# A change to a kernel

A Trainium2 kernel in raw Bass. Each change is traced through the code before it is run; then its result is given, and at the end why.

## The inputs

The reference program's inputs, by name, type and shape:

~~~text
x: float32 [2, 2048, 640]
ctx_2048: float32 [2, 154, 1024]
fside_Bx4x4_0: float32 [2, 4, 4]
L0_xattn_w_q: float32 [640, 640]
L0_xattn_w_k: float32 [1024, 640]
L0_xattn_w_v: float32 [1024, 640]
L0_xattn_w_k_ip: float32 [1024, 640]
L0_xattn_w_v_ip: float32 [1024, 640]
L0_xattn_w_out: float32 [640, 640]
L0_xattn_b_out: float32 [640]
~~~

## The kernel

This version passes the check below.

~~~python
from contextlib import ExitStack
import numpy as np
import concourse.bass as bass
from concourse import mybir
F32 = mybir.dt.float32
F32R = mybir.dt.float32r
BF16 = mybir.dt.bfloat16
F16 = mybir.dt.float16
ALU = mybir.AluOpType
ACT = mybir.ActivationFunctionType
AX_X = mybir.AxisListType.X
P = 128
BATCHES, SEQ, D = 2, 2048, 640
CTX, CTX_D = 154, 1024
HEADS, DH = 20, 32
IP = 8
DUMMIES = 4
TEXT = CTX - IP
REM = TEXT - P
TAIL = REM + IP
NEG = -10000.0
SCALE = float(np.float32(1.0) / np.sqrt(np.float32(DH)))
KC = D // P
CC = CTX_D // P
GROUPS = HEADS // 4
QB = 256
QT = QB // P
BLOCKS = BATCHES * SEQ // QB
PER_BATCH = BLOCKS // BATCHES
VW = DH + 1
V_PARTS = 3
VB = VW + DH
VALUES = VB + DH
P_SLOTS = 3
HALF = D // 2
ROW_MASK, ROW_MAX = 96, 104
STACK = 120
GRID_W, GRID_H = 64, 32
SET_A, SET_B = (0, 1, 2), (3, 4)
FRONT, BACK, NEXT = "front", "back", "next"
STEPS = [
    (BACK, "AUX", 0), (BACK, "S", 3, 0), (FRONT, "Q", 0), (BACK, "S", 3, 1), (FRONT, "Q", 1), (BACK, "S", 4, 0),
    (BACK, "ST", 0, 0), (BACK, "ST", 0, 1), (BACK, "S", 4, 1), (FRONT, "Q", 2), (BACK, "ST", 0, 2), (BACK, "ST", 1, 0),
    (BACK, "AUX", 1), (BACK, "ST", 1, 1), (FRONT, "Q", 3), (BACK, "PV", 0, 0), (BACK, "ST", 1, 2), (BACK, "ST", 2, 0),
    (BACK, "PV", 0, 1), (BACK, "ST", 2, 1), (BACK, "PV", 1, 0), (BACK, "ST", 2, 2), (BACK, "ST", 3, 0),
    (BACK, "PV", 1, 1), (BACK, "ST", 3, 1), (BACK, "PV", 2, 0), (BACK, "ST", 3, 2), (BACK, "PV", 2, 1),
    (BACK, "ST", 4, 0), (FRONT, "Q", 4), (BACK, "ST", 4, 1), (BACK, "ST", 4, 2), (BACK, "PV", 3, 0), (BACK, "PV", 3, 1),
    (NEXT, "X", 0), (BACK, "PV", 4, 0), (BACK, "PV", 4, 1), (FRONT, "S", 0, 0), (BACK, "AT", 0, 0), (BACK, "AT", 0, 1),
    (NEXT, "X", 1), (NEXT, "X", 2), (FRONT, "S", 0, 1), (BACK, "AT", 1, 0), (BACK, "AT", 1, 1), (BACK, "O", 0, 0),
    (FRONT, "S", 1, 0), (BACK, "O", 0, 1), (FRONT, "S", 1, 1), (BACK, "O", 1, 0), (FRONT, "S", 2, 0), (FRONT, "S", 2, 1),
    (BACK, "O", 1, 1),
]
X_CHUNKS = ((0, 2), (2, 4), (4, 5))
NX = len(X_CHUNKS)
AT_CHUNKS = ((0, 4), (4, 5))
V_UNITS = [(keys, c0, c1) for keys in ("ip", "rest", "batch 0", "batch 1") for c0, c1 in ((0, 512), (512, D))]
V_PLACES = {("X", 0): (0, 1), ("S", 1, 0): (2, 3), ("S", 2, 0): (4, 5), None: (6, 7)}
W_O_PLACE = ("S", 2, 0)
COUNTS = {0: (0, 3), 1: (3, 4), 3: (4, 7), 4: (7, 8)}
GENERAL = {"X": 1, "AUX": 1, "Q": 1}
SCORES = {"S": 2}
def uses(stage, table):
    return sum(table.get(s[1], 0) for s in STEPS if s[0] == stage)
GEN_F, GEN_B, GEN_N = (uses(stage, GENERAL) for stage in (FRONT, BACK, NEXT))
SC_F, SC_B = uses(FRONT, SCORES), uses(BACK, SCORES)
GEN_ALL = GEN_F + GEN_B + GEN_N
class Iteration:
    def __init__(self, t, stages, front_batch, back_batch):
        self.t, self.stages = t, stages
        self.front, self.back, self.next = (stage in stages for stage in (FRONT, BACK, NEXT))
        self.batch = {FRONT: front_batch, BACK: back_batch, NEXT: None}
        if isinstance(t, int) and t == 0:
            self.gen0, self.sc0 = GEN_N, 0
        else:
            self.gen0, self.sc0 = t * GEN_ALL + (GEN_N - GEN_B), t * (SC_F + SC_B) - SC_B
            if isinstance(t, int) and t == BLOCKS:
                self.gen0 -= GEN_N
        self.parity = (self.gen0 if isinstance(t, int) else GEN_N - GEN_B) % 2
    def steps(self, late=None):
        gen = sc = 0
        steps = []
        for stage, kind, *args in STEPS:
            if stage in self.stages:
                steps.append((stage, kind, args, gen, sc))
                gen += GENERAL.get(kind, 0)
                sc += SCORES.get(kind, 0)
        if late:
            places = [i + 0.5 + late[1] if step[1] == late[0] else i for i, step in enumerate(steps)]
            steps = [steps[i] for i in sorted(range(len(steps)), key=lambda i: places[i])]
        return steps
    def gen_after(self, kind, *args, use=0):
        for _, k, a, gen, _ in self.steps():
            if k == kind and tuple(a) == args:
                return self.gen0 + gen + use + 1
def iterations(engine, body):
    body(Iteration(0, (FRONT, NEXT), 0, 0))
    with engine.Fori(1, PER_BATCH) as t:
        body(Iteration(t, (FRONT, BACK, NEXT), 0, 0))
    body(Iteration(PER_BATCH, (FRONT, BACK, NEXT), 1, 0))
    with engine.Fori(PER_BATCH + 1, BLOCKS - 1) as t:
        body(Iteration(t, (FRONT, BACK, NEXT), 1, 1))
    body(Iteration(BLOCKS - 1, (FRONT, BACK), 1, 1))
    body(Iteration(BLOCKS, (BACK,), 1, 1))
def attention_kernel(nc, x, ctx, boxes, wq, wk, wv, wk_ip, wv_ip, wo, b_out,
                     c_ident, c_grid, c_rows, c_ones, c_pick, out):
    x_rows = x.rearrange("b s d -> (b s) d")
    out_rows = out.rearrange("b s d -> (b s) d")
    mask_dram = nc.dram_tensor("mask_scratch", (IP, BATCHES * SEQ), F32, kind="Internal").ap()
    with ExitStack() as stack:
        def sb(name, shape, dt=F32, where=stack):
            return where.enter_context(nc.sbuf_tensor(name, shape, dt))
        def sem(name):
            return stack.enter_context(nc.semaphore(name))
        ident = sb("ident", [P, P])
        with ExitStack() as setup:
            wq_raw, wo_raw = sb("wq_raw", [P, KC, D], where=setup), sb("wo_raw", [P, 2 * KC, D], where=setup)
        wq_lo = sb("wq_lo", [P, KC, D], F32R)
        wo_both = sb("wo_both", [P, 2 * KC, D], F32R)
        wo_hi, wo_lo = wo_both[:, 0:KC, :], wo_both[:, KC:2 * KC, :]
        wq_hi = sb("wq_hi", [P, KC, D], F32R)
        k_stack = [sb(f"k_stack{b}", [P, HEADS, CTX], F32R) for b in range(BATCHES)]
        k_tail = [sb(f"k_tail{b}", [P, HEADS, P], F32R) for b in range(BATCHES)]
        v_main = [sb(f"v_main{b}", [P, HEADS, VALUES], BF16) for b in range(BATCHES)]
        v_tail = [sb(f"v_tail{b}", [P, GROUPS, 8 * VW]) for b in range(BATCHES)]
        max_cols = [80, 16 * len(SET_B)]
        max_parts = [sb("max_parts_a", [P, QT, max_cols[0]], F32R), sb("max_parts_b", [P, QT, max_cols[1]], F32R)]
        neg_max = sb("neg_max", [P, QT, GROUPS, 8])
        x_in = sb("x_in", [P, QT, D])
        with ExitStack() as setup:
            ctx_main = sb("ctx_main", [P, BATCHES, CTX_D], where=setup)
            ctx_rest = sb("ctx_rest", [P, CTX_D], where=setup)
            mask = sb("mask", [IP, SEQ], where=setup)
            w_k_ip = sb("w_k_ip", [P, CC, D], where=setup)
            w_kv = sb("w_kv", [P, CC, D], where=setup)
            ctx_t = sb("ctx_t", [P, CC, BATCHES * CTX], where=setup)
            rest_t = sb("rest_t", [P, CC, BATCHES * TAIL], where=setup)
            small = sb("small", [16, 256], where=setup)
            pick = sb("pick", [16, BATCHES * IP], BF16, setup)
            with ExitStack() as first:
                row_raw = sb("row_raw", [STACK - ROW_MASK, 4 * CTX], where=first)
                row_consts = sb("row_consts", [STACK - ROW_MASK, 4 * CTX], F32R, first)
            v_rest = sb("v_rest", [BATCHES * REM, D], where=setup)
            v_rest_ip = sb("v_rest_ip", [BATCHES * IP, D], where=setup)
            v_left = sb("v_left", [P, 512], where=setup)
        w_v_ip = wo_raw[:, 0:CC, :]
        inside = wo_raw[0:9, CC:2 * KC, :].bitcast(BF16).rearrange("p a b -> p (a b)")[:, 0:SEQ]
        k_hi, k_lo = (k_tail[i][:].rearrange("p h k -> p (h k)")[:, 0:GROUPS * BATCHES * CTX]
                      .rearrange("p (g b k) -> p g b k", g=GROUPS, b=BATCHES) for i in range(2))
        xt_hi, xt_lo = sb("xt_hi", [P, KC, QB], F32R), sb("xt_lo", [P, KC, QB], F32R)
        q_hi, q_lo = sb("q_hi", [P, GROUPS, QB], F32R), sb("q_lo", [P, GROUPS, QB], F32R)
        q_stack = sb("q_stack", [P, HEADS, QB], F32R)
        aux_rows = [sb("aux_a", [16 * len(SET_A), QB], F32R), sb("aux_b", [16 * len(SET_B), QB], F32R)]
        p_lo = sb("p_lo", [P, P_SLOTS, 4, QB], F16)
        with ExitStack() as turns:
            at_hi_0, at_lo_0 = (sb(f"at_{part}_0", [P, QT, 4 * P], F32R, turns) for part in ("hi", "lo"))
            at_hi_1, at_lo_1 = (sb(f"at_{part}_1", [P, QT, P], F32R, turns) for part in ("hi", "lo"))
            at_hi, at_lo = (at_hi_0, at_hi_1), (at_lo_0, at_lo_1)
        p_whole = sb("p_whole", [P, 2, 2, QB])
        p_hi = sb("p_hi", [P, P_SLOTS, 4, QB], F16)
        p_tail = sb("p_tail", [P, P_SLOTS, QB])
        inv_den = sb("inv_den", [P, QT, 8])
        o_parts = sb("o_parts", [P, QT, 12, DH])
        attn = sb("attn", [P, QT, D])
        bias = sb("bias", [P, D])
        x_res = sb("x_res", [P, QT, D])
        out_sb = sb("out_sb", [P, QT, D])
        psum = stack.enter_context(nc.psum_tensor("psum", [P, 8 * 512], F32))
        bank = [psum[:, 512 * i:512 * (i + 1)] for i in range(8)]
        general, scores, product, scores_t = bank[0:2], bank[2:4], bank[4:6], bank[6:8]
        product_1 = [psum[:, 512 * (4 + qt):512 * (4 + qt) + 8 * VB].rearrange("p (e d) -> p e d", d=VB)[:, :, 0:VW]
                     for qt in range(QT)]
        product_2 = [bank[4 + qt][:, 0:4 * VB].rearrange("p (e d) -> p e d", d=VB)[:, :, VW:VB] for qt in range(QT)]
        s_ident, s_ctx, s_grid, s_rows = sem("ident_in"), sem("ctx_in"), sem("grid_in"), sem("stack_rows_in")
        s_ones_row = sem("ones_row_filled")
        s_row_raw, s_row_consts = sem("row_consts_in"), sem("row_consts_ready")
        s_wk = [sem(f"wk_in{g}") for g in range(GROUPS)]
        s_wv, s_wv_ip, s_wq, s_wo = sem("wv_in"), sem("wv_ip_in"), sem("wq_in"), sem("wo_in")
        s_ones, s_bias, s_fill, s_ktail_zero = sem("ones_in"), sem("bias_in"), sem("filled"), sem("k_tail_zero")
        s_ctx_tr, s_ctx_t, s_ctx_t_act = sem("ctx_transposed"), sem("ctx_t_ready"), sem("ctx_t_ready_act")
        s_kp, s_khi, s_klo = sem("k_product"), sem("k_hi_ready"), sem("k_lo_ready")
        s_kst = [sem(f"k_stack{b}_in") for b in range(BATCHES)]
        s_vp, s_vc, s_vt, s_ktail = sem("v_product"), sem("v_copied"), sem("v_tail_in"), sem("k_tail_ready")
        s_vsplit = sem("v_split")
        s_wsplit_hi, s_wsplit = sem("w_hi_ready"), sem("w_lo_ready")
        s_msk, s_cnt, s_mval = sem("mask_chain"), sem("mask_counts"), sem("mask_values")
        x_loaded, xt_ready, xh_done = sem("x_loaded"), sem("x_transposed"), sem("xt_hi_ready")
        gen_freed = sem("general_bank_freed")
        q_ready, qh_done = sem("q_product"), sem("q_hi_ready")
        stack_in = [sem("stack_a_in"), sem("stack_b_in")]
        s_ready, s_freed = sem("scores_ready"), sem("maxima_taken")
        split_hi, split_done = sem("max_hi_ready"), [sem("max_a_split"), sem("max_b_split")]
        aux_ready, aux_in = sem("maxima_transposed"), [sem("aux_a_in"), sem("aux_b_in")]
        norm_first = sem("first_part_normalised")
        p_split, att_half = sem("p_lo_ready"), sem("attn_half_ready")
        st_ready, exp_done = sem("scores_t_ready"), sem("exp_done")
        pv_ready, recip_done, norm_done, att_done = sem("pv_ready"), sem("recip_done"), sem("normalised"), sem("attn_ready")
        at_ready, ah_done, al_done = ([sem(f"{name}_{u}") for u in range(2)]
                                      for name in ("attn_transposed", "at_hi_ready", "at_lo_ready"))
        o_ready, out_done = sem("out_product"), sem("out_ready")
        stored = sem("dram_stored")
        xr_loaded, xr_ready = sem("x_res_loaded"), sem("x_res_biased")
        STACK_PARTS = ((0, "hi"), (32, "lo"), (64, "hi"))
        K_PARTS = ((0, k_hi), (32, k_hi), (64, k_lo))
        N_STACK_DMAS = 4 * len(STACK_PARTS) + 1
        def k_bank(g):
            return bank[5 + g % 3]
        def v_bank(n):
            return bank[4 + n % 4]
        def column_group(w, g):
            return w.rearrange("(c p) n -> p c n", p=P)[:, :, P * g:P * (g + 1)]
        block = stack.enter_context(nc.Block())
        @block.sync
        def _(sp):
            sp.dma_start(ctx_main[:], ctx[:, 0:P, :].rearrange("b p c -> p b c")).then_inc(s_ctx, 16)
            sp.dma_start(ident[:], c_ident).then_inc(s_ident, 16)
            for b in range(BATCHES):
                sp.dma_start(ctx_rest[REM * b:REM * (b + 1), :], ctx[b, P:TEXT, :]).then_inc(s_ctx, 16)
                o = BATCHES * REM + IP * b
                sp.dma_start(ctx_rest[o:o + IP, :], ctx[b, TEXT:CTX, :]).then_inc(s_ctx, 16)
            sp.dma_start(small[0:8, 0:4], boxes.rearrange("b m c -> (b m) c")).then_inc(s_grid, 16)
            sp.dma_start(small[0:8, 8:8 + GRID_W + GRID_H], c_grid).then_inc(s_grid, 16)
            sp.dma_start(small[0:9, 128:128 + BATCHES * IP], c_pick).then_inc(s_grid, 16)
            sp.dma_start(row_raw[:], c_rows).then_inc(s_row_raw, 16)
            for g in range(GROUPS):
                cols = slice(P * g, P * (g + 1))
                sp.dma_start(w_kv[:, :, cols], column_group(wk, g)).then_inc(s_wk[g], 16)
                sp.dma_start(w_k_ip[:, :, cols], column_group(wk_ip, g)).then_inc(s_wk[g], 16)
            sp.dma_start(wq_raw[:], wq.rearrange("(c p) n -> p c n", p=P)).then_inc(s_wq, 16)
            sp.dma_start(x_in[:], x_rows[0:QB, :].rearrange("(a p) d -> p a d", p=P)).then_inc(x_loaded, 16)
            sp.wait_ge(s_row_consts, 1)
            for b in range(BATCHES):
                sp.dma_start(k_stack[b][ROW_MASK:STACK, :, :].bitcast(F32).rearrange("p (g j) k -> p g (j k)", j=4),
                             row_consts[:].bitcast(F32).unsqueeze(1).to_broadcast([STACK - ROW_MASK, GROUPS, 4 * CTX])
                             ).then_inc(s_rows, 16)
                sp.dma_start(v_tail[b][:], c_ones.unsqueeze(1).to_broadcast([P, GROUPS, 8 * VW])).then_inc(s_ones, 16)
            for g in range(GROUPS):
                sp.wait_ge(s_kp, g + 1)
                sp.dma_start(w_kv[:, :, P * g:P * (g + 1)], column_group(wv, g)).then_inc(s_wv, 16)
                if g in (1, 4):
                    b = 0 if g == 1 else 1
                    sp.wait_ge(s_mval, 4 * (b + 1))
                    sp.dma_start(mask_dram[:, b * SEQ:(b + 1) * SEQ], mask[:]).then_inc(stored, 16)
            sp.dma_start(w_v_ip, wv_ip.rearrange("(c p) n -> p c n", p=P)).then_inc(s_wv_ip, 16)
            def keys_to_stack(b):
                for row, src in K_PARTS:
                    for j in range(4):
                        sp.dma_start(k_stack[b][row:row + DH, j:HEADS:4, :].bitcast(F32),
                                     src[DH * j:DH * (j + 1), :, b, :].bitcast(F32)).then_inc(s_kst[b], 16)
            def rest_of_setup():
                sp.wait_ge(s_vp, 2)
                sp.dma_start(wo_raw[:, KC:2 * KC, :], wo.rearrange("(c p) n -> p c n", p=P)).then_inc(s_wo, 16)
                keys_to_stack(1)
                sp.wait_ge(s_ones, 16 * BATCHES)
                sp.wait_ge(s_vc, 4)
                for b in range(BATCHES):
                    for j in range(4):
                        r = 32 * j
                        sp.dma_start(v_tail[b][r:r + REM, :, VW * j:VW * j + DH],
                                     v_rest[REM * b:REM * (b + 1), :].rearrange("p (g j d) -> p g j d", j=4, d=DH)[:, :, j, :]
                                     ).then_inc(s_vt, 16)
                        sp.dma_start(v_tail[b][r + REM:r + TAIL, :, VW * (4 + j):VW * (4 + j) + DH],
                                     v_rest_ip[IP * b:IP * (b + 1), :].rearrange("p (g j d) -> p g j d", j=4, d=DH)[:, :, j, :]
                                     ).then_inc(s_vt, 16)
                sp.wait_ge(s_vp, len(V_UNITS))
                sp.dma_start(bias[:], b_out.rearrange("(a n) -> a n", a=1).to_broadcast([P, D])).then_inc(s_bias, 16)
            def body(it):
                t = it.t
                for n, groups in enumerate((SET_A, SET_B)):
                    if it.back:
                        sp.wait_ge(gen_freed, it.gen_after("AUX", n))
                        for i, g in enumerate(groups):
                            src = aux_rows[n][16 * i:16 * (i + 1), :].bitcast(F32).unsqueeze(1).to_broadcast([16, 4, QB])
                            sp.dma_start(q_stack[ROW_MAX:STACK, 4 * g:4 * g + 4, :].bitcast(F32), src
                                         ).then_inc(aux_in[n], 16)
                    if n == 0 and it.next:
                        sp.wait_ge(xt_ready, t * NX + NX)
                        sp.dma_start(x_in[:], x_rows[bass.ds(t * QB + QB, QB), :].rearrange("(a p) d -> p a d", p=P)
                                     ).then_inc(x_loaded, 16)
                if it.back:
                    sp.wait_ge(stored, t * 16 * QT)
                    sp.dma_start(x_res[:], x_rows[bass.ds(t * QB - QB, QB), :].rearrange("(a p) d -> p a d", p=P)
                                 ).then_inc(xr_loaded, 16)
                if not it.back:
                    sp.wait_ge(s_klo, 2 * GROUPS)
                    keys_to_stack(0)
                for n, groups in enumerate((SET_A, SET_B)):
                    g0, g1 = groups[0], groups[-1] + 1
                    if it.front:
                        sp.wait_ge(gen_freed, it.gen_after("Q", g1 - 1))
                        if it.back:
                            sp.wait_ge(st_ready, 15 * t - 15 + 3 * g1)
                        for row, part in STACK_PARTS:
                            src = q_hi if part == "hi" else q_lo
                            for j in range(4):
                                sp.dma_start(q_stack[row:row + DH, 4 * g0 + j:4 * g1:4, :].bitcast(F32),
                                             src[DH * j:DH * (j + 1), g0:g1, :].bitcast(F32)).then_inc(stack_in[n], 16)
                        src = mask_dram[:, bass.ds(t * QB, QB)].unsqueeze(1).to_broadcast([IP, 4 * len(groups), QB])
                        sp.dma_start(q_stack[ROW_MASK:ROW_MAX, 4 * g0:4 * g1, :].bitcast(F32), src
                                     ).then_inc(stack_in[n], 16)
                if not it.back:
                    rest_of_setup()
                if it.back:
                    for qt in range(QT):
                        sp.wait_ge(out_done, t * 4 - 4 + 2 * qt + 2)
                        sp.dma_start(out_rows[bass.ds(t * QB - QB + qt * P, P), :], out_sb[:, qt, :]).then_inc(stored, 16)
            iterations(sp, body)
            sp.wait_ge(stored, 16 * (BATCHES + QT * BLOCKS))
        @block.gpsimd
        def _(pool):
            nc.gpsimd.memset(inside, 1.0).then_inc(s_ones_row, 1)
            nc.gpsimd.memset(max_parts[0][:].bitcast(mybir.dt.uint32), 0).then_inc(s_fill, 1)
            for b in range(BATCHES):
                nc.gpsimd.memset(v_main[b][:, :, DH:VW], 1.0).then_inc(s_fill, 1)
            for b in range(BATCHES):
                pool.wait_ge(s_kst[b], 16 * 12)
            for b in range(BATCHES):
                nc.gpsimd.memset(k_tail[b][:].bitcast(mybir.dt.uint32), 0).then_inc(s_ktail_zero, 1)
            pool.wait_ge(s_wsplit_hi, 2)
            nc.gpsimd.tensor_tensor(wo_lo, wo_raw[:, KC:2 * KC, :], wo_hi.bitcast(F32), ALU.subtract).then_inc(s_wsplit, 1)
            pool.wait_ge(s_bias, 16)
            def body(it):
                t = it.t
                for stage, kind, args, gen, sc in it.steps():
                    if kind == "PV":
                        g, qt = args
                        pool.wait_ge(norm_first, t * 10 - 10 + 2 * g + qt + 1)
                        cols = attn[:, qt, P * g:P * (g + 1)].rearrange("p (h d) -> p h d", d=DH)
                        nc.gpsimd.tensor_tensor(cols, o_parts[:, qt, 0:4, :], o_parts[:, qt, 4:8, :], ALU.add
                                                ).then_inc(att_half, 1)
                        pool.wait_ge(att_half, t * 10 - 10 + 2 * g + qt + 1)
                        pool.wait_ge(norm_done, t * 10 - 10 + 2 * g + qt + 1)
                        nc.gpsimd.tensor_tensor(cols, cols, o_parts[:, qt, 8:12, :], ALU.add).then_inc(att_done, 1)
                        if (g, qt) == (GROUPS - 1, QT - 1):
                            pool.wait_ge(xr_loaded, t * 16)
                            nc.gpsimd.tensor_tensor(x_res[:], x_res[:], bias[:].unsqueeze(1).to_broadcast([P, QT, D]),
                                                    ALU.add).then_inc(xr_ready, 1)
            iterations(pool, body)
        @block.scalar
        def _(act):
            for b in range(BATCHES):
                act.wait_ge(s_ctx_tr, 2 * b + 1)
                nc.scalar.activation(ctx_t[:, 0:4, b * TEXT:b * TEXT + P],
                                     bank[2 * b][:].rearrange("p (c k) -> p c k", c=4), ACT.Copy).then_inc(s_ctx_t_act, 1)
            for g in range(GROUPS):
                act.wait_ge(s_kp, g + 1)
                ps = k_bank(g)
                nc.scalar.activation(k_hi[:, g, :, 0:TEXT],
                                     ps[:, 0:BATCHES * TEXT].rearrange("p (b k) -> p b k", b=BATCHES),
                                     ACT.Copy, scale=SCALE).then_inc(s_khi, 1)
                nc.scalar.activation(k_hi[:, g, :, TEXT:CTX],
                                     ps[:, BATCHES * TEXT:BATCHES * CTX].rearrange("p (b k) -> p b k", b=BATCHES),
                                     ACT.Copy, scale=SCALE).then_inc(s_khi, 1)
                if g == 3:
                    act.wait_ge(s_wq, 16)
                    nc.scalar.activation(wq_hi[:], wq_raw[:], ACT.Copy).then_inc(s_wsplit_hi, 1)
            def copy_values(units):
                for n in units:
                    keys, c0, c1 = V_UNITS[n]
                    act.wait_ge(s_vp, n + 1)
                    src = v_bank(n)[:, 0:c1 - c0]
                    if keys in ("ip", "rest"):
                        dst = v_rest_ip if keys == "ip" else v_rest
                        nc.scalar.activation(dst[:, c0:c1], src[0:dst.shape[0], :], ACT.Copy).then_inc(s_vc, 1)
                    else:
                        b = 0 if keys == "batch 0" else 1
                        nc.scalar.activation(v_main[b][:, c0 // DH:c1 // DH, 0:DH], src.rearrange("p (h d) -> p h d", d=DH),
                                             ACT.Copy).then_inc(s_vc, 1)
            def x_high(u, count, ps):
                c0, c1 = X_CHUNKS[u]
                act.wait_ge(xt_ready, count)
                nc.scalar.activation(xt_hi[:, c0:c1, :].rearrange("p c q -> p (c q)"), ps[:, 0:(c1 - c0) * QB], ACT.Copy
                                     ).then_inc(xh_done, 1)
            for u in range(NX):
                x_high(u, u + 1, general[u % 2])
            def body(it):
                t = it.t
                if not it.back:
                    act.wait_ge(s_fill, 1 + BATCHES)
                    act.wait_ge(stored, 16 * BATCHES)
                    act.wait_ge(s_rows, 16 * BATCHES)
                for stage, kind, args, gen, sc in it.steps():
                    bank_a = general[(it.parity + gen) % 2]
                    if not it.back:
                        copy_values(V_PLACES.get((kind, *args), ()))
                        if (kind, *args) == W_O_PLACE:
                            act.wait_ge(s_wo, 16)
                            nc.scalar.activation(wo_hi, wo_raw[:, KC:2 * KC, :], ACT.Copy).then_inc(s_wsplit_hi, 1)
                    if kind == "X":
                        if args[0] == 0:
                            act.wait_ge(q_ready, t * GROUPS + GROUPS)
                        x_high(args[0], t * NX + NX + args[0] + 1, bank_a)
                    if kind == "Q":
                        g = args[0]
                        n = 0 if g in SET_A else 1
                        act.wait_ge(q_ready, t * GROUPS + g + 1)
                        if it.back:
                            act.wait_ge(stack_in[n], t * (16 * N_STACK_DMAS))
                        nc.scalar.activation(q_hi[:, g, :], bank_a[:, 0:QB], ACT.Copy).then_inc(qh_done, 1)
                    if kind == "ST":
                        g, u = args
                        act.wait_ge(st_ready, t * 15 - 15 + 3 * g + u + 1)
                        src = scores_t[(3 * g + u) % 2]
                        if u < 2:
                            if g > 0:
                                act.wait_ge(p_split, t * 10 - 10 + 2 * g + u - 1)
                            nc.scalar.activation(p_whole[:, u, :, :].rearrange("p h q -> p (h q)"), src[:], ACT.Exp)
                            nc.scalar.activation(p_hi[:, -g % P_SLOTS, 2 * u:2 * u + 2, :].rearrange("p h q -> p (h q)"), src[:],
                                                 ACT.Exp).then_inc(exp_done, 1)
                        else:
                            nc.scalar.activation(p_tail[:, -g % P_SLOTS, :], src[:, 0:QB], ACT.Exp).then_inc(exp_done, 1)
                    if kind == "AT":
                        qt, u = args
                        if (qt, u) == (0, 0):
                            act.wait_ge(p_split, t * 10 + 0)
                        act.wait_ge(at_ready[u], t * 2 - 2 + qt + 1)
                        c0, c1 = AT_CHUNKS[u]
                        nc.scalar.activation(at_hi[u][:, qt, :], scores_t[u][:, 0:P * (c1 - c0)], ACT.Copy
                                             ).then_inc(ah_done[u], 1)
                if not it.back:
                    copy_values(V_PLACES[None])
            iterations(act, body)
        @block.vector
        def _(dve):
            box, xs, ys = small[0:8, 0:4], small[0:8, 8:8 + GRID_W], small[0:8, 8 + GRID_W:8 + GRID_W + GRID_H]
            gx, gy = small[0:8, 144:144 + GRID_W], small[0:8, 208:208 + GRID_H]
            dve.wait_ge(s_grid, 48)
            nc.vector.tensor_copy(pick[0:9, :], small[0:9, 128:128 + BATCHES * IP])
            nc.vector.tensor_scalar(gx, xs, box[:, 0:1], None, ALU.is_ge)
            nc.vector.tensor_scalar(gy, ys, box[:, 1:2], None, ALU.is_ge).then_inc(s_msk, 1)
            dve.wait_ge(s_msk, 1)
            nc.vector.scalar_tensor_tensor(out=gx, in0=xs, scalar=box[:, 2:3], in1=gx, op0=ALU.is_le, op1=ALU.mult)
            nc.vector.scalar_tensor_tensor(out=gy, in0=ys, scalar=box[:, 3:4], in1=gy, op0=ALU.is_le, op1=ALU.mult
                                           ).then_inc(s_msk, 1)
            for b in range(BATCHES):
                dve.wait_ge(s_ctx_tr, 2 * b + 2)
                nc.vector.tensor_copy(ctx_t[:, 4:8, b * TEXT:b * TEXT + P],
                                      bank[2 * b + 1][:].rearrange("p (c k) -> p c k", c=4)).then_inc(s_ctx_t, 1)
            dve.wait_ge(s_ctx_tr, 5)
            rest = bank[4][:, 0:CC * BATCHES * TAIL].rearrange("p (c k) -> p c k", c=CC)
            nc.vector.tensor_copy(rest_t[:], rest)
            for b in range(BATCHES):
                nc.vector.tensor_copy(ctx_t[:, :, b * TEXT + P:(b + 1) * TEXT], rest[:, :, b * REM:(b + 1) * REM])
            nc.vector.tensor_copy(ctx_t[:, :, BATCHES * TEXT:], rest[:, :, BATCHES * REM:]).then_inc(s_ctx_t, 1)
            dve.wait_ge(s_ones_row, 1)
            dve.wait_ge(s_msk, 2)
            nc.vector.tensor_tensor(inside[0:8, :].rearrange("p (y x) -> p y x", x=GRID_W),
                                    gy.unsqueeze(2).to_broadcast([8, GRID_H, GRID_W]),
                                    gx.unsqueeze(1).to_broadcast([8, GRID_H, GRID_W]), ALU.mult).then_inc(s_msk, 1)
            dve.wait_ge(s_row_raw, 16)
            nc.vector.tensor_copy(row_consts[:], row_raw[:]).then_inc(s_row_consts, 1)
            def mask_values(first, end):
                for n in range(first, end):
                    dve.wait_ge(s_cnt, n + 1)
                    if n == 4:
                        dve.wait_ge(stored, 16)
                    c = n % 4
                    nc.vector.tensor_scalar(mask[:, 512 * c:512 * (c + 1)], bank[2 + n % 3][0:IP, :], -1.0, -NEG,
                                            ALU.max, ALU.mult).then_inc(s_mval, 1)
            for g in range(GROUPS):
                ps = k_bank(g)
                dve.wait_ge(s_khi, 2 * g + 2)
                for u, (c0, c1, k0, k1) in enumerate(((0, BATCHES * TEXT, 0, TEXT),
                                                      (BATCHES * TEXT, BATCHES * CTX, TEXT, CTX))):
                    for b in range(BATCHES):
                        w = (c1 - c0) // BATCHES
                        last = nc.vector.scalar_tensor_tensor(
                            out=k_lo[:, g, b, k0:k1], in0=ps[:, c0 + b * w:c0 + (b + 1) * w], scalar=SCALE,
                            in1=k_hi[:, g, b, k0:k1].bitcast(F32), op0=ALU.mult, op1=ALU.subtract)
                    last.then_inc(s_klo, 1)
                if g in COUNTS:
                    mask_values(*COUNTS[g])
                if g == 3:
                    dve.wait_ge(s_wsplit_hi, 1)
                    nc.vector.tensor_tensor(wq_lo[:], wq_raw[:], wq_hi[:].bitcast(F32), ALU.subtract
                                            ).then_inc(s_wsplit, 1)
            def split_values(units):
                for n in units:
                    keys, c0, c1 = V_UNITS[n]
                    if keys in ("ip", "rest"):
                        continue
                    dve.wait_ge(s_vc, n + 1)
                    first, second, third = (v_main[0 if keys == "batch 0" else 1][:, c0 // DH:c1 // DH, c:c + DH]
                                            for c in (0, VW, VB))
                    left = v_left[:, 0:c1 - c0].rearrange("p (h d) -> p h d", d=DH)
                    done = V_PARTS * (n - 4)
                    if done:
                        dve.wait_ge(s_vsplit, done)
                    nc.vector.tensor_tensor(left, v_bank(n)[:, 0:c1 - c0].rearrange("p (h d) -> p h d", d=DH), first,
                                            ALU.subtract).then_inc(s_vsplit, 1)
                    dve.wait_ge(s_vsplit, done + 1)
                    nc.vector.tensor_copy(second, left).then_inc(s_vsplit, 1)
                    dve.wait_ge(s_vsplit, done + 2)
                    nc.vector.tensor_tensor(third, left, second, ALU.subtract).then_inc(s_vsplit, 1)
            def rest_of_setup():
                dve.wait_ge(s_ktail_zero, BATCHES)
                dve.wait_ge(s_rows, 16 * BATCHES)
                for b in range(BATCHES):
                    for j in range(4):
                        nc.vector.tensor_copy(k_tail[b][0:STACK, j:HEADS:4, 32 * j:32 * j + TAIL],
                                              k_stack[b][0:STACK, j:HEADS:4, P:CTX].bitcast(F32)).then_inc(s_ktail, 1)
                split_values(V_PLACES[None])
            def x_low(u, count, ps):
                c0, c1 = X_CHUNKS[u]
                dve.wait_ge(xh_done, count)
                nc.vector.tensor_tensor(xt_lo[:, c0:c1, :].rearrange("p c q -> p (c q)"), ps[:, 0:(c1 - c0) * QB],
                                        xt_hi[:, c0:c1, :].bitcast(F32).rearrange("p c q -> p (c q)"),
                                        ALU.subtract).then_inc(gen_freed, 1)
            for u in range(NX):
                x_low(u, u + 1, general[u % 2])
            def body(it):
                t = it.t
                if not it.back:
                    dve.wait_ge(s_fill, 1 + BATCHES)
                for stage, kind, args, gen, sc in it.steps(late=("ST", 2)):
                    if not it.back:
                        split_values(V_PLACES.get((kind, *args), ()))
                    bank_a = general[(it.parity + gen) % 2]
                    if kind == "X":
                        x_low(args[0], t * NX + NX + args[0] + 1, bank_a)
                    if kind == "Q":
                        g = args[0]
                        dve.wait_ge(qh_done, t * GROUPS + g + 1)
                        nc.vector.tensor_tensor(q_lo[:, g, :], bank_a[:, 0:QB], q_hi[:, g, :].bitcast(F32),
                                                ALU.subtract).then_inc(gen_freed, 1)
                    if kind == "S":
                        g, qt = args
                        for pair in range(2):
                            dve.wait_ge(s_ready, it.sc0 + sc + pair + 1)
                            src = scores[(sc + pair) % 2][:, 0:2 * CTX].rearrange("p (h k) -> p h k", h=2)
                            dst = neg_max[:, qt, g, 4 * pair:4 * pair + 4].rearrange("p (h s) -> p h s", s=2)
                            nc.vector.tensor_reduce(dst[:, :, 0], src[:, :, 0:TEXT], AX_X, ALU.max, negate=True)
                            nc.vector.tensor_reduce(dst[:, :, 1], src[:, :, TEXT:CTX], AX_X, ALU.max, negate=True
                                                    ).then_inc(s_freed, 1)
                        for n, groups in enumerate((SET_A, SET_B)):
                            if (g, qt) == (groups[-1], QT - 1):
                                c0, c1 = 8 * groups[0], 8 * (groups[-1] + 1)
                                parts = max_parts[n][:, :, 0:2 * (c1 - c0)].rearrange("p a (m e) -> p a m e", e=2)
                                whole = neg_max[:].rearrange("p a g e -> p a (g e)")[:, :, c0:c1]
                                dve.wait_ge(s_freed, it.sc0 + sc + 2)
                                nc.vector.tensor_copy(parts[:, :, :, 0], whole).then_inc(split_hi, 1)
                                dve.wait_ge(split_hi, t * 2 + (1 if n == 0 else 0))
                                nc.vector.tensor_tensor(parts[:, :, :, 1], whole, parts[:, :, :, 0].bitcast(F32),
                                                        ALU.subtract).then_inc(split_done[n], 1)
                    if kind == "AUX":
                        n = args[0]
                        dve.wait_ge(aux_ready, t * 2 - 2 + n + 1)
                        nc.vector.tensor_copy(aux_rows[n][:], bank_a[0:aux_rows[n].shape[0], 0:QB]
                                              ).then_inc(gen_freed, 1)
                    if kind == "ST" and args[1] < 2:
                        g, u = args
                        dve.wait_ge(exp_done, t * 15 - 15 + 3 * g + u + 1)
                        nc.vector.tensor_tensor(p_lo[:, -g % P_SLOTS, 2 * u:2 * u + 2, :], p_whole[:, u, :, :],
                                                p_hi[:, -g % P_SLOTS, 2 * u:2 * u + 2, :], ALU.subtract).then_inc(p_split, 1)
                    if kind == "PV":
                        g, qt = args
                        n = t * 10 - 10 + 2 * g + qt
                        dve.wait_ge(pv_ready, n + 1)
                        nc.vector.reciprocal(inv_den[:, qt, :], product_1[qt][:, :, DH]).then_inc(recip_done, 1)
                        dve.wait_ge(recip_done, n + 1)
                        if g > 0:
                            dve.wait_ge(att_done, n - 1)
                        nc.vector.tensor_tensor(o_parts[:, qt, 0:8, :], product_1[qt][:, :, 0:DH],
                                                inv_den[:, qt, :].unsqueeze(2).to_broadcast([P, 8, DH]), ALU.mult
                                                ).then_inc(norm_first, 1)
                        nc.vector.tensor_tensor(o_parts[:, qt, 8:12, :], product_2[qt],
                                                inv_den[:, qt, 0:4].unsqueeze(2).to_broadcast([P, 4, DH]), ALU.mult
                                                ).then_inc(norm_done, 1)
                    if kind == "AT":
                        qt, u = args
                        dve.wait_ge(ah_done[u], t * 2 - 2 + qt + 1)
                        c0, c1 = AT_CHUNKS[u]
                        nc.vector.tensor_tensor(at_lo[u][:, qt, :], scores_t[u][:, 0:P * (c1 - c0)],
                                                at_hi[u][:, qt, :].bitcast(F32), ALU.subtract).then_inc(al_done[u], 1)
                    if kind == "O":
                        qt, half = args
                        if (qt, half) == (0, 0):
                            dve.wait_ge(xr_ready, t + 0)
                        dve.wait_ge(o_ready, t * 4 - 4 + 2 * qt + half + 1)
                        cols = slice(HALF * half, HALF * (half + 1))
                        nc.vector.tensor_tensor(out_sb[:, qt, cols], product[half][:, 0:HALF], x_res[:, qt, cols], ALU.add
                                                ).then_inc(out_done, 1)
                if not it.back:
                    rest_of_setup()
            iterations(dve, body)
        @block.tensor
        def _(pe):
            pe.wait_ge(s_ident, 16)
            pe.wait_ge(s_ctx, 16 * 5)
            for b in range(BATCHES):
                for half in range(2):
                    for c in range(4):
                        last = nc.tensor.transpose(bank[2 * b + half][:, P * c:P * (c + 1)],
                                                   ctx_main[:, b, P * (4 * half + c):P * (4 * half + c + 1)], ident[:])
                    last.then_inc(s_ctx_tr, 1)
            n = BATCHES * TAIL
            for c in range(CC):
                last = nc.tensor.transpose(bank[4][:, n * c:n * (c + 1)], ctx_rest[0:n, P * c:P * (c + 1)], ident[0:n, 0:n])
            last.then_inc(s_ctx_tr, 1)
            pe.wait_ge(s_ctx_t, BATCHES + 1)
            pe.wait_ge(s_ctx_t_act, BATCHES)
            text, both = BATCHES * TEXT, BATCHES * CTX
            for g in range(GROUPS):
                pe.wait_ge(s_wk[g], 32)
                if g >= 3:
                    pe.wait_ge(s_klo, 2 * (g - 2))
                ps = k_bank(g)
                for c in range(CC):
                    nc.tensor.matmul(ps[:, 0:text], w_kv[:, c, P * g:P * (g + 1)], ctx_t[:, c, 0:text],
                                     start=(c == 0), stop=(c == CC - 1))
                for c in range(CC):
                    last = nc.tensor.matmul(ps[:, text:both], w_k_ip[:, c, P * g:P * (g + 1)], ctx_t[:, c, text:both],
                                            start=(c == 0), stop=(c == CC - 1))
                last.then_inc(s_kp, 1)
                for n in range(*COUNTS.get(g, (0, 0))):
                    if n == 0:
                        pe.wait_ge(s_msk, 3)
                    b, c = n // 4, n % 4
                    if n >= 3:
                        pe.wait_ge(s_mval, n - 2)
                    nc.tensor.matmul(bank[2 + n % 3][0:IP, :], pick[0:9, IP * b:IP * (b + 1)],
                                     inside[:, 512 * c:512 * (c + 1)], start=True, stop=True).then_inc(s_cnt, 1)
            def make_values(units):
                for n in units:
                    keys, c0, c1 = V_UNITS[n]
                    if n == 0:
                        pe.wait_ge(s_klo, 2 * GROUPS)
                        pe.wait_ge(s_mval, 2 * 4)
                        pe.wait_ge(s_wv_ip, 16)
                    if n == 2:
                        pe.wait_ge(s_wv, 16 * GROUPS)
                    if n >= 4:
                        pe.wait_ge(s_vc, n - 3)
                    rows = {"ip": rest_t[:, :, BATCHES * REM:], "rest": rest_t[:, :, 0:BATCHES * REM],
                            "batch 0": ctx_t[:, :, 0:P], "batch 1": ctx_t[:, :, TEXT:TEXT + P]}[keys]
                    for c in range(CC):
                        last = nc.tensor.matmul(v_bank(n)[0:rows.shape[2], 0:c1 - c0], rows[:, c, :],
                                                (w_v_ip if keys == "ip" else w_kv)[:, c, c0:c1],
                                                start=(c == 0), stop=(c == CC - 1))
                    last.then_inc(s_vp, 1)
            def transpose_x(u, ps):
                c0, c1 = X_CHUNKS[u]
                for c in range(c0, c1):
                    for qt in range(QT):
                        at = (c - c0) * QB + qt * P
                        last = nc.tensor.transpose(ps[:, at:at + P], x_in[:, qt, P * c:P * (c + 1)], ident[:])
                last.then_inc(xt_ready, 1)
            pe.wait_ge(x_loaded, 16)
            for u in range(NX):
                if u >= 2:
                    pe.wait_ge(gen_freed, u - 1)
                transpose_x(u, general[u % 2])
            def free_general(it, gen):
                pe.wait_ge(gen_freed, it.gen0 + gen - 1)
            def split_product(ps, lhs_hi, lhs_lo, rhs_hi, rhs_lo):
                terms = [(l, r, c) for c in range(KC) for l, r in ((lhs_hi, rhs_hi), (lhs_lo, rhs_hi), (lhs_hi, rhs_lo))]
                for i, (l, r, c) in enumerate(terms):
                    last = nc.tensor.matmul(ps, l(c), r(c), start=(i == 0), stop=(i == len(terms) - 1))
                return last
            def body(it):
                t = it.t
                if not it.back:
                    pe.wait_ge(s_wsplit, 1)
                if it.back and it.batch[FRONT] != it.batch[BACK]:
                    pe.wait_ge(s_vsplit, 4 * V_PARTS)
                for stage, kind, args, gen, sc in it.steps():
                    if not it.back:
                        make_values(V_PLACES.get((kind, *args), ()))
                        if (kind, *args) == ("S", 0, 0):
                            pe.wait_ge(s_kst[0], 16 * 12)
                            pe.wait_ge(s_rows, 16 * BATCHES)
                    batch = it.batch[stage]
                    bank_a = general[(it.parity + gen) % 2]
                    if kind == "X":
                        if args[0] == 0:
                            pe.wait_ge(x_loaded, t * 16 + 32)
                        free_general(it, gen)
                        transpose_x(args[0], bank_a)
                    if kind == "Q":
                        g = args[0]
                        if g == 0:
                            pe.wait_ge(gen_freed, it.gen0 + 0)
                        free_general(it, gen)
                        cols = slice(P * g, P * (g + 1))
                        split_product(bank_a[:, 0:QB],
                                      lambda c: wq_hi[:, c, cols], lambda c: wq_lo[:, c, cols],
                                      lambda c: xt_hi[:, c, :], lambda c: xt_lo[:, c, :]).then_inc(q_ready, 1)
                    if kind == "S":
                        g, qt = args
                        if qt == 0 and g in (SET_A[0], SET_B[0]):
                            n = 0 if g in SET_A else 1
                            blocks = t + 1 if stage == FRONT else t + 0
                            pe.wait_ge(stack_in[n], blocks * (16 * N_STACK_DMAS))
                        for pair in range(2):
                            if it.back or sc + pair >= 2:
                                pe.wait_ge(s_freed, it.sc0 + sc + pair - 1)
                            for i in range(2):
                                h = 4 * g + 2 * pair + i
                                last = nc.tensor.matmul(scores[(sc + pair) % 2][:, i * CTX:(i + 1) * CTX],
                                                        q_stack[0:ROW_MAX, h, P * qt:P * (qt + 1)],
                                                        k_stack[batch][0:ROW_MAX, h, :], start=True, stop=True)
                            last.then_inc(s_ready, 1)
                    if kind == "AUX":
                        n = args[0]
                        pe.wait_ge(split_done[n], t + 0)
                        free_general(it, gen)
                        for qt in range(QT):
                            last = nc.tensor.transpose(bank_a[0:max_cols[n], P * qt:P * (qt + 1)],
                                                       max_parts[n][:, qt, :].bitcast(F32), ident[:])
                        last.then_inc(aux_ready, 1)
                    if kind == "ST":
                        g, u = args
                        if u == 0 and g in (SET_A[0], SET_B[0]):
                            n = 0 if g in SET_A else 1
                            pe.wait_ge(aux_in[n], t * (16 * len((SET_A, SET_B)[n])))
                        if g or u > 1:
                            pe.wait_ge(exp_done, t * 15 - 15 + 3 * g + u - 1)
                        ps = scores_t[(3 * g + u) % 2]
                        if u < 2:
                            for i in range(2):
                                h = 4 * g + 2 * u + i
                                last = nc.tensor.matmul(ps[:, QB * i:QB * (i + 1)], k_stack[batch][0:STACK, h, 0:P],
                                                        q_stack[0:STACK, h, :], start=True, stop=True)
                        else:
                            for i in range(4):
                                h = 4 * g + i
                                last = nc.tensor.matmul(ps[:, 0:QB], k_tail[batch][0:STACK, h, :],
                                                        q_stack[0:STACK, h, :], start=(i == 0), stop=(i == 3))
                        last.then_inc(st_ready, 1)
                    if kind == "PV":
                        g, qt = args
                        if qt == 0:
                            pe.wait_ge(exp_done, t * 15 - 15 + 3 * g + 3)
                            pe.wait_ge(p_split, t * 10 - 10 + 2 * g + 2)
                        if g > 0:
                            pe.wait_ge(norm_done, t * 10 - 10 + 2 * g + qt - 1)
                        queries = slice(P * qt, P * (qt + 1))
                        nc.tensor.matmul(product_1[qt][:, 0:8, :], p_tail[:, -g % P_SLOTS, queries],
                                         v_tail[batch][:, g, :].rearrange("p (e d) -> p e d", d=VW), start=True, stop=False)
                        for j in range(4):
                            values = v_main[batch][:, 4 * g + j, :]
                            lo, hi = (p[:, -g % P_SLOTS, j, queries] for p in (p_lo, p_hi))
                            nc.tensor.matmul(product[qt][:, VB * j + VW:VB * (j + 1)], hi, values[:, VB:VALUES],
                                             start=False, stop=False)
                            nc.tensor.matmul(product[qt][:, VB * j:VB * (j + 1)], hi, values[:, 0:VB], start=False, stop=False)
                            last = nc.tensor.matmul(product[qt][:, VB * j:VB * (j + 1)], lo, values[:, 0:VB],
                                                    start=False, stop=(j == 3))
                        last.then_inc(pv_ready, 1)
                    if kind == "AT":
                        qt, u = args
                        if (qt, u) == (0, 0):
                            pe.wait_ge(exp_done, t * 15 + 0)
                        if qt > 0:
                            pe.wait_ge(al_done[u], t * 2 - 2 + qt)
                        pe.wait_ge(att_done, t * 10 - 10 + (7 if u == 0 else 9) + qt)
                        c0, c1 = AT_CHUNKS[u]
                        for c in range(c0, c1):
                            last = nc.tensor.transpose(scores_t[u][:, P * (c - c0):P * (c - c0 + 1)],
                                                       attn[:, qt, P * c:P * (c + 1)], ident[:])
                        last.then_inc(at_ready[u], 1)
                    if kind == "O":
                        qt, half = args
                        if half == 0:
                            for u in range(2):
                                pe.wait_ge(al_done[u], t * 2 - 2 + qt + 1)
                        if qt > 0:
                            pe.wait_ge(out_done, t * 4 - 4 + 2 * qt + half - 1)
                        cols = slice(HALF * half, HALF * (half + 1))
                        def chunk(parts, c):
                            return parts[0][:, qt, P * c:P * (c + 1)] if c < AT_CHUNKS[0][1] else parts[1][:, qt, :]
                        split_product(product[half][:, 0:HALF], lambda c: chunk(at_hi, c), lambda c: chunk(at_lo, c),
                                      lambda c: wo_hi[:, c, cols], lambda c: wo_lo[:, c, cols]).then_inc(o_ready, 1)
                if not it.back:
                    make_values(V_PLACES[None])
                    pe.wait_ge(s_vc, len(V_UNITS))
                    pe.wait_ge(s_vsplit, 3 * V_PARTS + 1)
                    pe.wait_ge(s_ktail, 4 * BATCHES)
                    pe.wait_ge(s_vt, 16 * 8 * BATCHES)
                    pe.wait_ge(s_wsplit, 2)
            iterations(pe, body)
_INS = ["x", "ctx_2048", "fside_Bx4x4_0", "L0_xattn_w_q", "L0_xattn_w_k", "L0_xattn_w_v",
        "L0_xattn_w_k_ip", "L0_xattn_w_v_ip", "L0_xattn_w_out", "L0_xattn_b_out"]
def shape_constants():
    grid = np.zeros((8, GRID_W + GRID_H), np.float32)
    grid[:, :GRID_W] = np.linspace(0.0, 1.0, GRID_W, dtype=np.float32)
    grid[:, GRID_W:] = np.linspace(0.0, 1.0, GRID_H, dtype=np.float32)
    rows = np.zeros((STACK - ROW_MASK, 4, CTX), np.float32)
    for r in range(IP):
        rows[r, :, TEXT + r] = 1.0
    for j in range(4):
        rows[IP + 4 * j:IP + 4 * j + 2, j, :TEXT] = 1.0
        rows[IP + 4 * j + 2:IP + 4 * j + 4, j, TEXT:] = 1.0
    ones = np.zeros((P, 8, VW), np.float32)
    for j in range(4):
        ones[32 * j:32 * j + REM, j, DH] = 1.0
        ones[32 * j + REM:32 * j + TAIL, 4 + j, DH] = 1.0
    pick = np.zeros((9, BATCHES, IP), np.float32)
    for b in range(BATCHES):
        for m in range(4):
            pick[4 * b + m, b, :DUMMIES] = -1.0
            pick[4 * b + m, b, DUMMIES + m] = 1.0
        pick[8, b, DUMMIES:] = -1.0
    return {"identity": np.eye(P, dtype=np.float32), "grid": grid, "stack_rows": rows.reshape(STACK - ROW_MASK, -1),
            "tail_ones": ones.reshape(P, -1), "mask_pick": pick.reshape(9, -1)}
def kernel(**inputs):
    import concourse.bacc as bacc
    from concourse.bass_utils import run_bass_kernel_spmd
    nc = bacc.Bacc("TRN2", target_bir_lowering=False, num_devices=1)
    arrays = {f"in_{name}": np.ascontiguousarray(inputs[name]) for name in _INS}
    arrays |= {f"const_{name}": a for name, a in shape_constants().items()}
    args = [nc.dram_tensor(name, a.shape, mybir.dt.from_np(a.dtype), kind="ExternalInput").ap()
            for name, a in arrays.items()]
    out = nc.dram_tensor("out_0", (BATCHES, SEQ, D), F32, kind="ExternalOutput").ap()
    attention_kernel(nc, *args, out)
    r = run_bass_kernel_spmd(nc, [arrays], core_ids=[0])
    return r.results[0]["out_0"]
~~~

## The check

Each version is built for the chip and then run in the instruction-level simulator with its race detector on. The run must end, and the outputs must be finite and agree with the reference within bounds. A version can fail by a data race, a semaphore race, a deadlock, NaN or inf, wrong values, a read of memory that it has not written, or a refusal by the build. The simulator fills memory that was never written with NaN and refuses most reads of bytes that still belong to an earlier tile. The race detector takes semaphore waits and drains, with what follows from them, as order. Queue order serves between TensorE's matmuls and transposes, except in the row-tile case below; on another engine it does not order a compute instruction's write after an earlier compute instruction's read, whatever the distance. It also counts as data races, when nothing orders them, two engines on one PSUM bank and 32-partition quadrant, reads included; two matmuls from different row tiles of one tiling mode into one bank and quadrant; and two Pool instructions in which different Q7 cores both read or both write the same 16 partitions, the cores being counted from each operand's start partition. A wait on an engine's compute instruction covers its earlier compute instructions. Most reads of SBUF or PSUM bytes last written under another tensor's name are refused, padding included.

## Change 1, to the kernel above

~~~diff
--- before.py
+++ after.py
@@ -158,6 +158,7 @@
         p_whole = sb("p_whole", [P, 2, 2, QB])
         p_hi = sb("p_hi", [P, P_SLOTS, 4, QB], F16)
         p_tail = sb("p_tail", [P, P_SLOTS, QB])
+        extra = sb("extra", [P, 1536])
         inv_den = sb("inv_den", [P, QT, 8])
         o_parts = sb("o_parts", [P, QT, 12, DH])
         attn = sb("attn", [P, QT, D])
~~~

### Trace

1. The diff has one hunk. `extra = sb("extra", [P, 1536])` is allocated between `p_tail` and `inv_den`. It takes 1536 x 4 = 6144 bytes per partition, and no instruction names it. No semaphore, bank, index or wait changes. `inv_den`, `o_parts`, `attn`, `bias`, `x_res` and `out_sb` all move up by 6144 bytes.

2. Does it fit? Bytes per partition, in order:
   - `ident` 512, `wq_lo` 12800, `wo_both` 25600, `wq_hi` 12800: 51712.
   - `k_stack` 2 x 12320, `k_tail` 2 x 10240: 96832.
   - `v_main` 2 x 3880, `v_tail` 2 x 5280: 115152.
   - `max_parts` 640 + 256, `neg_max` 320, `x_in` 5120: 121488.
   - `xt_*` 10240, `q_hi`/`q_lo` 10240, `q_stack` 20480, `aux_rows` 2048: 164496.
   - `p_lo` 6144, `p_whole` 4096, `p_hi` 6144, `p_tail` 3072: 183952.
   - `extra` 6144: 190096.
   - `inv_den` 64, `o_parts` 3072, `attn` 5120, `bias` 2560, `x_res` 5120, `out_sb` 5120: 211152.

   The Trainium skill's SBUF page gives about 208 KiB usable. That leaves about 1,650 bytes, enough for the few tens of bytes that rounding `v_main` could add. The sum fits.

3. The second `with ExitStack() as setup` frees its tensors at 121488, so later tensors lie over them. Setup layout:
   - `ctx_main` 121488, `ctx_rest` 129680, `mask` 133776, `w_k_ip` 141968.
   - `w_kv` 162448–182928, `ctx_t` 182928–192784, `rest_t` 192784–194448.
   - `small` 194448–195472, `pick` 195472–195504.
   - `row_raw` 195504–197968 and `row_consts` 197968–200432, freed and reused by `v_rest` 195504–198064 and `v_rest_ip` 198064–200624.
   - `v_left` 200624–202672.

   Any padding ahead of 121488 shifts both layouts alike, so the overlaps stand.

4. New places of the moved tensors other than `inv_den`, old in brackets for all but `out_sb`:
   - `o_parts` 190160–193232 (184016–187088).
   - `attn` 193232–198352 (187088–192208).
   - `bias` 198352–200912 (192208–194768).
   - `x_res` 200912–206032 (194768–199888).
   - `out_sb` 206032–211152.

   `bias` used to lie over `ctx_t`, `rest_t` and the start of `small`. It now lies over `v_rest_ip` and the first 288 bytes (72 fp32) of `v_left`.

5. Is the early write of `bias` ordered after the last use of those bytes? In SP's `rest_of_setup` it is issued after `sp.wait_ge(s_vp, len(V_UNITS))`, that is `s_vp` >= 8. This covers the value matmuls, which read `ctx_t` and `rest_t`, and so the old neighbours. It need not cover every reader downstream of those matmuls.

6. `v_rest_ip` first. Just above, SP issues DMAs reading `v_rest_ip[IP * b:IP * (b + 1), :]`, each with `.then_inc(s_vt, 16)`. SP never waits on `s_vt`; the only such wait is PE's `pe.wait_ge(s_vt, 16 * 8 * BATCHES)`, after its last `make_values`. The eighth `s_vp` increment therefore does not depend on those reads. The skill's DMA page says DMAs on one queue are not ordered without a completion semaphore, and that nothing orders them across engines. The `v_rest_ip` reads (rows 0–15) and the `bias` write to all 128 partitions are unordered.

7. `v_left` next. DVE runs `split_values(V_PLACES[None])`, units 6 and 7, at the end of its own `rest_of_setup`. Unit 7 waits `s_vc` >= 8, which ACT raises only after `s_vp` >= 8. From `s_vp` = 8 two paths run free: SP starts `bias`, while ACT copies and DVE then writes `v_left` and reads it twice. Unit 7 uses 128 columns, unit 6 uses 512; both cover the 72 shared columns. DVE also sits first behind `s_ktail_zero` and eight `k_tail` copies, so its `v_left` writes may well land on an already loaded `bias`. No wait on `s_bias` exists on DVE, and none on `s_vsplit` on SP. The conflict is a write against writes and reads on every schedule.

8. Remaining moves. `x_res` overlays `v_left` too, but its first load at t = 1 follows `gen_freed` for AUX 1, which DVE raises after its setup splits; that closes. `attn` and `o_parts` are first written in iteration 1, after PE has waited for `s_vt` and DVE has finished setup; that closes as well. `out_sb` lies above all setup tensors.

9. Weighing: space is sufficient by about 1,650 bytes, and the unused tensor itself is harmless. The shift puts the `bias` load over `v_rest_ip` and `v_left` while both are live, with no semaphore between. Overwritten `bias` bytes could also be refused as another tensor's when Pool reads them, but that comes later, in iteration 1. The forecast is a data race in setup at the `bias` DMA.

Verdict before the run: it fails with a data race (chance of passing: 5 in 100).

### Result

The version failed with a data race.

~~~text
RaceCondition: Single-core race (core 0)
WRITE(bias) without proper synchronization with prior op READ(v_rest_ip) that updates v_tail_in to 32, but this WRITE only waited on v_tail_in >= 0. Both are SDMA packets (numbered per (queue, engine) ring, over the whole run, in the order their producers registered them): prior is packets on HWDGE queue of SP (qSPDynamicHW) engines 0,1,2,3,4,5,6,7 (#87 on engine 0); current is packets on HWDGE queue of SP (qSPDynamicHW) engines 0,1,2,3,4,5,6,7,8,9,10,11,12,13,14,15 (#102 on engine 0): the two DMAs spray these bytes over their engines differently (or the simulator does not know which engine mo [cut]
Prior Instruction I-154 :  SP DMACopy out=[dt.float32@v_tail0_set+23892:[[1320, 8], [264, 5], [1, 32]]] in=[dt.float32@v_rest_ip_set:[[640, 8], [128, 5], [1, 32]]] queue=qSPDynamicHW mode=Copy oob_is_err=True cce_op=AluOpType.bypass single_packet=False ant_dge_precooked=False  update:S[v_tail_in]+=16
Current Instruction I-170 :  SP DMACopy wait:S[v_product]>=8 out=[dt.float32@bias_set:[[640, 128], [1, 640]]] in=[dt.float32@in_L0_xattn_b_out_set:[[0, 128], [1, 640]]] queue=qSPDynamicHW mode=Copy oob_is_err=True cce_op=AluOpType.bypass single_packet=False ant_dge_precooked=True  update:S[bias_in]+=16
~~~

## Trying a fix

Step 6 found this: `I-154` reads `v_rest_ip` and raises `v_tail_in` to 32, while `I-170`, the `bias` load, waits only on `v_product` >= 8. The message is cut. SP needs all 256 of `s_vt`, and all 12 of `s_vsplit` for step 7's `v_left`.

~~~diff
--- before.py
+++ after.py
@@ -264,4 +264,6 @@
                                      ).then_inc(s_vt, 16)
                 sp.wait_ge(s_vp, len(V_UNITS))
+                sp.wait_ge(s_vt, 16 * 8 * BATCHES)
+                sp.wait_ge(s_vsplit, 4 * V_PARTS)
                 sp.dma_start(bias[:], b_out.rearrange("(a n) -> a n", a=1).to_broadcast([P, D])).then_inc(s_bias, 16)
             def body(it):
~~~

The sixteen DMAs that end the reads of `v_rest_ip` give `s_vt` 256, and four split units give `s_vsplit` 12, the last after both reads of `v_left`. No producer of either count needs `bias`: only Pool waits on it, after its `k_tail` memsets, so no cycle of waits appears. The later `x_res` load then also follows the splits. The layout is unchanged. A hidden overlap is the remaining, small risk. Chance of passing: 93 in 100.

The patched version passed the check.

The pass bears out that the added waits remove the reported race; of the two, it is the `s_vt` wait that orders `bias` after the `v_rest_ip` reads. The `s_vsplit` wait was not tested alone, and the patched version was not run on a chip. "The sixteen DMAs that end the reads of `v_rest_ip`" is wrong: eight read it and eight read `v_rest`, on one shared `s_vt`. The patch cures and keeps `extra`, giving up the load's overlap with those DMAs and the splits.

## Why change 1 failed

The Trainium skill's DMA page decides the case: nothing orders SP's DMAs across the engines, even when one queue issued them, except a wait for a completion semaphore, with what follows from it. The message puts the `v_rest_ip` read on engines 0 to 7 and the `bias` write on engines 0 to 15, and says that the two may spray these bytes over their engines differently. Before the change, `bias` lay over `ctx_t`, `rest_t` and the start of `small`, whose last uses come before `s_vp` reaches 8. A chip could be harmed (not run): the load may overwrite `v_rest_ip` before it is read, and DVE's later `v_left` writes may land in `bias`.

The trace in hindsight. The real cause was reached. Step 6 decided it, resting on the layout of steps 2 to 4, whose total 211152 and 288 bytes of `v_left` recount correctly. Step 6 puts its rule too broadly: within one ring, that is one queue of one engine, a later packet's write does come after an earlier packet's read. The race needs packets on different engines, which the message shows.

The second fault, `v_left` against `bias` in step 7, follows from the code, but no run reported it. The patched version closes it with the `s_vsplit` wait, since the twelfth increment follows both reads of `v_left` for the last unit. The pass agrees with step 8 on the remaining moves, and shows that the space suffices and that the unused tensor is harmless in itself.

The later refusal mentioned in step 9 stays open for the failing version, whose run stopped at the race.

To carry over. When an allocation, even an unused one, is added before tensors that reuse the bytes of freed setup tensors, recompute the overlaps. For each early write into a moved tensor, check that its waits, with what follows from them, order it after the last readers and writers of the new bytes. An earlier DMA on the same queue counts among them, since its packets may run on other engines.
